# A change to a kernel

A Trainium2 kernel in raw Bass. Each change is traced through the code before it is run; then its result is given, and at the end why.

## The inputs

The reference program's inputs, by name, type and shape:

~~~text
L0_attn_x: float32 [2, 1024, 128]
L0_attn_Wq: float32 [128, 128]
L0_attn_bq: float32 [128]
L0_attn_Wk: float32 [128, 128]
L0_attn_bk: float32 [128]
L0_attn_Wv: float32 [128, 128]
L0_attn_bv: float32 [128]
L0_attn_Wo: float32 [128, 128]
L0_attn_bo: float32 [128]
L0_ffn_router_w: float32 [128, 8]
L0_ffn_router_b: float32 [8]
L0_ffn_expert_up: float32 [8, 512, 128]
L0_ffn_expert_down: float32 [8, 128, 512]
L1_attn_norm_w: float32 [128]
L1_attn_x_proj_w: float32 [136, 128]
L1_attn_dt_proj_w: float32 [128, 8]
L1_attn_dt_proj_b: float32 [128]
L1_attn_A_log: float32 [128, 64]
L1_attn_D: float32 [128]
L1_attn_out_proj_w: float32 [128, 128]
L1_ffn_w_router: float32 [128, 8]
L1_ffn_b_router: float32 [8]
L1_ffn_w1: float32 [8, 128, 256]
L1_ffn_b1: float32 [8, 256]
L1_ffn_w2: float32 [8, 256, 128]
L1_ffn_b2: float32 [8, 128]
~~~

## The kernel

This version passes the check below. Parts that the changes do not touch are left out, as marked.

~~~python
from contextlib import ExitStack
import numpy as np
import concourse.bass as bass
from concourse import mybir
ACT = mybir.ActivationFunctionType
ALU = mybir.AluOpType
AX = mybir.AxisListType
F32 = mybir.dt.float32
F32R = mybir.dt.float32r
BF16 = mybir.dt.bfloat16
I32 = mybir.dt.int32
U32 = mybir.dt.uint32
P = 128
D = 128
B, S = 2, 1024
T = B * S
NT = T // P
TB = 512
NTB = T // TB
TPB = TB // P
# ... lines 21 to 24 left out
H, HD = 16, 8
HG = 4
HR = 64
HP = P // HR
# ... lines 29 to 34 left out
SCALE = HD ** -0.5
MASKED = -1e30
STATE = 64
RANK = 8
CHUNK = 64
# ... lines 40 to 42 left out
TU = 4
TC = 8
NC = NSTEP // TC
NUN = NSTEP // TU
W = NM * D
HALF = W // 2
RG = 4
KR = 12
RUNS = ((0, 3), (3, 2), (5, 1))
DG = 10
NDG = -(-D // DG)
DBK = 512 // (NM * TU)
BKU = D // DBK
NPART = 3
YP = 2
TI = 4
NI = NSTEP // TI
# ... lines 60 to 63 left out
NTL = HT + E - 1
TOP = 2
NTG = TOP * HT + E - 1
LOADS = ((0, 2), (2, 7), (7, NTL))
STORES = ((0, 5), (5, 10), (10, 13), (13, NTL))
# ... lines 69 to 72 left out
GMOVE = 16 * TOP * HT
GKEEP = (16, 16)
# ... lines 75 to 83 stand in the diff
    with ExitStack() as ctx:
        def sb(name, shape, dt=F32):
            return ctx.enter_context(nc.sbuf_tensor(name, shape, dt))
# ... lines 87 to 91 left out
        xnT = sb("xnT", [P, T])
        ident = sb("ident", [P, P])
        stats = sb("stats", [P, TPB, 6])
        mv = sb("mv", [P, TPB, 2])
        veps = sb("veps", [P, NT])
        eps = sb("eps", [P, 1])
# ... lines 98 to 104 left out
        wqkv = sb("wqkv", [P, 3 * D])
        bqkv = sb("bqkv", [P, 3 * D])
# ... lines 107 to 112 stand in the diff
        osum = sb("osum", [P, 4, HG, 1])
        xpw = sb("xpw", [P, RANK + 2 * STATE])
        xpb = sb("xpb", [P, 3 * STATE])
        dtw = sb("dtw", [RANK, D])
        dtb = sb("dtb", [P, 1])
# ... lines 118 to 120 left out
        alog = sb("alog", [P, STATE])
        apart = sb("apart", [P, NPART, STATE], BF16)
# ... lines 123 to 202 left out
        rot = carve(2 * T + P)
        rotv = rot[:, 0:2 * T].rearrange("p (c i d) -> p c i d", c=2, d=D)
# ... lines 205 to 209 left out
        dts0 = carve(NDG * NM * TC // 2)
        decayf = [carve(TU * W) for _ in range(2)]
        hsf = [carve(W) for _ in range(3)]
# ... lines 213 to 216 left out
        usf = [stage_b[:, n * TI * 4 * D:(n + 1) * TI * 4 * D] for n in (0, 2)]
        bsf = [stage_b[:, n * TI * 4 * P:(n + 1) * TI * 4 * P] for n in (1, 3)]
        us = [f.rearrange("p (t m d) -> p t m d", m=4, d=D) for f in usf]
        bs = [f.rearrange("p (t m n) -> p t m n", m=4, n=P) for f in bsf]
        dts1 = xn[:].rearrange("p i d -> p (i d)")[:, 0:NDG * NM * TC // 2]
# ... lines 222 to 234 stand in the diff
        first_in = sem("first_in")
        x1_in = sem("x1_in")
# ... lines 237 to 247 left out
        stored = sem("stored")
        u_out = sem("u_out")
        dt0_out = sem("dt0_out")
        b_out = sem("b_out")
# ... lines 252 to 267 left out
        def at_least(e, s, v):
            if not (isinstance(v, int) and v <= 0):
                e.wait_ge(s, v)
# ... lines 271 to 274 left out
        ys_in = [sem("ys_in0"), sem("ys_in1")]
# ... lines 276 to 323 left out
        def relu_tasks(st, nxt):
            t = lambda w, g: (st, w, g)
            if st is relus[0]:
                before = []
                between = [(gelus[1], "gadd", 1)] + rows_of(st, 1) + [t(w, 1) for w in ROUTED]
                between += [t("add", n) for n in range(HT)] + rows_of(nxt, 0) + [(nxt, "rms", 0)]
# ... lines 330 to 339 left out
        AT = {k: sem(f"att_{k}") for k in (
            "qkv_done", "qkv_copied", "qkv_taken", "rotated",
            "causal_ready", "pads_ready", "parts", "unit_split", "v_placed", "q_turned0", "q_turned1", "k_turned0", "k_turned1", "returned",
            "returned_copied", "s_done", "max_done", "max_part", "negmax_ready",
            "st_done", "exp_done", "cut", "pv_done", "o_copied", "o_turned", "o_summed", "o_normed", "ctxT_turned", "ctxT_ready",
# ... lines 345 to 352 stand in the diff
        s_blocks = [(h, group, w)
# ... lines 354 to 393 left out
        after = [gelus[1]]
# ... lines 395 to 429 left out
        def _(sp):
# ... lines 431 to 499 left out
            def relu_tiles(st):
# ... lines 501 to 506 left out
                def put(b, stores):
                    for i0, i1 in stores:
                        sp.wait_ge(RT["y_copied"], (st["half"] + b) * NTL + i1)
                        sp.dma_start(scratch[f"ys{b}"][i0 * P:i1 * P, :].rearrange("(i p) d -> p i d", p=P), yt[:, b, i0:i1, :]
                                     ).then_inc(ys_in[b], 16)
# ... lines 512 to 521 left out
            if "scan" in stage_of:
                sp.wait_ge(apart_step, 5)
                sp.dma_start(scratch["ap"].rearrange("a d n -> d a n"), apart[:]).then_inc(stored, 16)
                sp.wait_ge(stored, 16)
                sp.wait_ge(SC["zeroed"], 2)
                for c0, na in RUNS:
                    for dg in range(DG):
                        for b in range(B):
                            r0 = KR * dg + 2 * c0 + b
                            sp.dma_start(aw[r0:r0 + 2 * na - 1:2, dg::DG, b * STATE:(b + 1) * STATE],
                                         scratch["ap"][NPART - na:NPART, dg::DG, :]).then_inc(aw_in, 16)
                def fetch_inputs(k):
                    for r in range(RG):
                        m2, hh = r // 2, r % 2
                        for c0, na in RUNS:
                            rows = slice(32 * r + 2 * c0, 32 * r + 2 * c0 + 2 * na)
                            for to, name, a0, landed in ((usf, "u", 0, u_in), (bsf, "b", NPART - na, b_in)):
                                of = scratch[name][m2, TI * k:TI * (k + 1), a0:a0 + na, :, hh, :]
                                sp.dma_start(to[k % 2][rows].rearrange("p (t n) -> p t n", t=TI),
                                             of.rearrange("t a b n -> (a b) t n")).then_inc(landed[k % 2], 16)
                def fetch_dt(k):
                    for dg in range(DG):
                        ng = len(range(dg, D, DG))
                        for c0, na in RUNS:
                            r0 = KR * dg + 2 * c0
# ... lines 547 to 577 stand in the diff
                fetch_dt(1)
                for k in range(2, NI):
                    sp.wait_ge(SC["in_done"], 3 * TI * (k - 1))
                    fetch_inputs(k)
# ... lines 582 to 590 left out
            for b in range(B):
# ... lines 592 to 598 stand in the diff
        def task_tensor(e, st, what, g):
# ... lines 600 to 602 left out
            elif what == "turn":
# ... lines 604 to 608 left out
                if bank == 0:
                    e.wait_ge(AT["proj_added"], NTB // B)
                for j in range(TPB):
                    at = xn_flat[:, bass.ds(xn_at(st, g) + j * P, P)]
                    mm = e.transpose(ps[:, bank, j * P:(j + 1) * P], at, ident[:])
                mm.then_inc(LN["tp_done"], 1)
            elif what == "glogits":
                q, bank = st["ghalf"] + g, route_bank(st, g)
                e.wait_ge(LN["xnT_ready"], st["turn"] + NTB // B * (g + 1))
                if bank == 7:
                    at_least(e, GT["slots_ready"], q)
# ... lines 620 to 623 left out
            elif what == "gcount":
# ... lines 625 to 628 left out
                to = ps[:, route_bank(st, g), HT * E:(2 * HT + 1) * E]
# ... lines 630 to 645 left out
            elif what == "rcount":
# ... lines 647 to 649 left out
                to = ps[:, 7, HT * E:(2 * HT + 1) * E]
# ... lines 651 to 783 left out
        def unit_tensor(e, items, u, par, first):
            for what, k, n in items:
# ... lines 786 to 832 left out
                elif what == "pv":
# ... lines 834 to 843 left out
                    for h in range(HG):
                        mm = e.matmul(ps[32 * h:32 * h + 32, 6 + half, q0:512], vpad[:, vp, j, h, :],
                                      probT[:, n % 2, h, 0:w], start=(j == 0), stop=(w == P),
                                      skip_group_check=True)
# ... lines 848 to 869 left out
        def context(e, g):
            for j in range(TPB):
                mm = e.transpose(ps[:, g % 2, j * P:(j + 1) * P], ctxv[:, TPB * g + j, :], ident[:])
            mm.then_inc(AT["ctxT_turned"], 1)
        def project(e, g, bank):
            e.wait_ge(AT["ctxT_ready"], g + 1)
            for j in range(TPB):
                i = TPB * g + j
                mm = e.matmul(ps[:, bank, j * P:(j + 1) * P], xnT[:, i * P:(i + 1) * P], wo[:], start=True, stop=True)
            mm.then_inc(AT["proj_done"], 1)
        def attention_tensor(e):
# ... lines 881 to 886 left out
            for g in range(EARLY, NTB):
                e.wait_ge(AT["proj_added"], g - 1)
                if g == EARLY:
                    e.wait_ge(GT["slots_ready"], after[0]["ghalf"] + 1)
# ... lines 891 to 904 stand in the diff
            u, q = unit_of(n)
            k, th = u * TU // TC, u % (TC // TU)
# ... lines 907 to 910 left out
            for j in range(DBK):
                d = q * DBK + j
                nk = KR * min(DG, D - d // DG * DG)
                of = dts[k % 2][0:nk, d // DG, :].rearrange("p (m t) -> p m t", t=TC)
                mm = e.matmul(ps[:, 4 + n % 2, j * 64:(j + 1) * 64], aw[0:nk, d, :],
                              of[:, :, th * TU:(th + 1) * TU], start=True, stop=True)
            mm.then_inc(SC["spread_done"], 1)
        def inputs(e, t, banks):
            k = t // TI
            if t % TI == 0 and 0 in banks:
                e.wait_ge(u_in[k % 2], 16 * RG * len(RUNS) * (k // 2 + 1))
                e.wait_ge(b_in[k % 2], 16 * RG * len(RUNS) * (k // 2 + 1))
            for mm_ in range(4):
                for r in banks:
                    rows = slice(32 * r, 32 * r + KR)
# ... lines 926 to 929 left out
        def state_out(e, t):
# ... lines 931 to 935 left out
            for mh in range(4):
                for ml in range(4):
                    m = 4 * mh + ml
                    mm = e.matmul(ps[32 * ml:32 * ml + 32, 6 + u % 2, 0:D], cz[:, u % 2, ml, (4 * mh + t4) * 32:(4 * mh + t4 + 1) * 32],
                                  hsf[t % 3][:, m * D:(m + 1) * D], start=(t4 == 0 and mh == 0),
                                  stop=(t4 == 3 and mh == 3), skip_group_check=True)
            mm.then_inc(SC["y_done"], 1)
        def state_turn(e, u):
            e.wait_ge(SC["y_copied"], u + 1)
            e.transpose(ps[:, 6 + u % 2, D:2 * D], ysb, ident[:]).then_inc(SC["y_turned"], 1)
        def scan_tensor(e):
            def turn_rows(g):
                if g >= 2:
                    e.wait_ge(SC["xd_ready"], g + 1)
                e.wait_ge(SC["xr_ready"], TPB * (g + 1))
                for j in range(TPB):
                    mm = e.transpose(ps[:, g, j * P:(j + 1) * P], xr[:, TPB * g + j, :], ident[:])
                mm.then_inc(SC["xr_turned"], 1)
            def low_rank(g):
                e.wait_ge(SC["xrT_ready"], g + 1)
                e.matmul(ps[0:RANK, g, :], xpw[:, 0:RANK], ut[:, g * TB:(g + 1) * TB],
                         start=True, stop=True).then_inc(SC["lo_done"], 1)
            def steps_of(g):
                e.wait_ge(SC["loT_ready"], g + 1)
                e.matmul(ps[:, g, :], dtw[:], loT[:, g % 2, :], start=True, stop=True).then_inc(SC["dt_done"], 1)
            def rows_b(g):
# ... lines 962 to 979 stand in the diff
                mm.then_inc(SC["xn_turned"], 1)
# ... lines 981 to 987 stand in the diff
                mm.then_inc(SC["skip_done"], 1)
            def turn_u(g):
                e.wait_ge(SC["u_ready"], g + 1)
                for j in range(TPB):
                    mm = e.transpose(ps[:, g, j * P:(j + 1) * P], ut[:, (TPB * g + j) * P:(TPB * g + j + 1) * P], ident[:])
                mm.then_inc(SC["u_turned"], 1)
            turn_rows(0)
            turn_rows(1)
            low_rank(0)
            low_rank(1)
            steps_of(0)
            steps_of(1)
            rows_b(0)
            rows_b(1)
            turn_norm(0)
# ... lines 1003 to 1030 stand in the diff
            inputs(e, 0, (0, 1))
            inputs(e, 0, (2, 3))
# ... lines 1033 to 1073 left out
        def _(e):
            e.wait_ge(first_in, 16 * 3)
            run_stages(e, attention_tensor, scan_tensor, gelu_mixture_tensor, relu_mixture_tensor)
        def task_scalar(e, st, what, g):
            if what == "rms":
                e.wait_ge(SC["rms_ready"], g + 1)
                half = slice(g * HT, (g + 1) * HT)
                e.activation(std[:, half], veps[:, half], ACT.Sqrt).then_inc(SC["rms_std"], 1)
            elif what == "stats":
                e.wait_ge(LN["var_ready"], st["norm"] + g + 1)
                e.activation(std[:, 0:TPB], mv[:, 0:TPB, 1], ACT.Sqrt, bias=eps[:, 0:1]).then_inc(LN["std_ready"], 1)
            elif what == "turn":
                e.wait_ge(LN["tp_done"], st["turn"] + g + 1)
                bank = task_bank(st, what, g)
                e.copy(xnT[:, bass.ts(g, TB)], ps[:, bank, :]).then_inc(LN["xnT_ready"], 1)
            elif what == "gweights":
                q = st["ghalf"] + g
                e.wait_ge(GT["shifted"], q + 1)
                e.activation(gshift[:, g], gshift[:, g], ACT.Exp).then_inc(GT["exp_done"], 1)
            elif what == "rweights":
                q = st["half"] + g
                e.wait_ge(RT["shifted"], q + 1)
                at_least(e, RT["slots_ready"], q + 1)
                e.activation(shifted8[:, g], shifted8[:, g], ACT.Exp).then_inc(RT["exp_done"], 1)
# ... lines 1098 to 1131 left out
        def relu_mixture_scalar(e, st, nxt):
# ... lines 1133 to 1136 left out
            for first, last in runs:
# ... lines 1138 to 1140 left out
                for s in range(first, last + 3):
# ... lines 1142 to 1146 left out
                    if first + 2 <= s <= last + 1:
# ... lines 1148 to 1154 left out
                        for c in range(nf):
                            a = e.activation(hT[:, n2 % 2, c, :], ps[:, 2 + n2 % 2, c * P:(c + 1) * P], ACT.Relu,
                                             bias=b1c[:, bass.ds(ex, 1), c:c + 1].rearrange("p e c -> p (e c)"))
# ... lines 1158 to 1160 left out
        def unit_scalar(e, items, u, par, first):
            for what, k, n in items:
# ... lines 1163 to 1168 left out
                elif what == "st":
# ... lines 1170 to 1176 left out
                    e.activation(probT[:, m % 2, 2 * pair:2 * pair + 2, 0:w],
                                 ps[:, 2 + 2 * pair:4 + 2 * pair, 0:w], ACT.Exp,
                                 scale=SCALE).then_inc(AT["exp_done"], 1)
                elif what == "ctx":
                    e.wait_ge(AT["ctxT_turned"], n + 1)
                    e.copy(xnT[:, n * TB:(n + 1) * TB], ps[:, n % 2, :]).then_inc(AT["ctxT_ready"], 1)
# ... lines 1183 to 1189 left out
                elif what == "ocopy":
                    e.wait_ge(AT["pv_done"], NST * v + (4, NST)[n] + 2)
                    e.copy(oT[:, n, :], ps[:, 6 + n, :]).then_inc(AT["o_copied"], 1)
        def take_qkv(e):
            for i in range(ST_, NT):
                e.wait_ge(AT["qkv_done"], i + 1)
                e.copy(qk[:, i].rearrange("p c d -> p (c d)"), ps[:, qkv_bank(i), 0:2 * D]).then_inc(AT["qkv_taken"], 1)
                e.copy(vall[:, i, :], ps[:, qkv_bank(i), 2 * D:3 * D]).then_inc(AT["qkv_taken"], 1)
        def attention_scalar(e):
# ... lines 1199 to 1204 left out
            for g in range(EARLY, NTB):
                e.wait_ge(AT["ctxT_turned"], g + 1)
                e.copy(xnT[:, g * TB:(g + 1) * TB], ps[:, g % 2, :]).then_inc(AT["ctxT_ready"], 1)
        def decay_bank(e, n):
            u, q = unit_of(n)
            d0 = q * DBK
# ... lines 1211 to 1217 stand in the diff
                e.wait_ge(SC["pool_multiplied"], YP * (TU * (u - 1) - 1))
            e.wait_ge(SC["spread_done"], n + 1)
            to = decayf[u % 2].rearrange("p (t m d) -> p t m d", t=TU, d=D)[:, :, :, d0:d0 + DBK]
# ... lines 1221 to 1226 stand in the diff
                rows = slice(64 * b, 64 * b + 64)
                to = cz[rows, u % 2, :, 16 * b:16 * b + 15 * 33 + 1:33].rearrange("p l (h t) -> p l h t", t=TU)
                of = cT[rows].rearrange("p (h l t) -> p l h t", h=4, l=4)[:, :, :, u * TU:(u + 1) * TU]
                e.copy(to, of).then_inc(SC["c_placed"], 1)
        def state_copy(e, u):
# ... lines 1232 to 1234 left out
            e.copy(ysb, ps[:, 6 + u % 2, 0:D]).then_inc(SC["y_copied"], 1)
        def state_place(e, u):
            e.wait_ge(SC["y_turned"], u + 1)
            to = yT.rearrange("p (b h l m t) -> p b m h l t", b=B, h=2, l=4, m=2)
            of = ps[:, 6 + u % 2, D:2 * D].rearrange("p (l b m h t) -> p b m h l t", l=4, b=B, m=2, h=2)
            for b in range(B):
                for m2 in range(2):
                    ins = e.copy(to[:, b, m2, :, :, u * TU:(u + 1) * TU], of[:, b, m2])
            ins.then_inc(SC["yT_ready"], 1)
        def scan_scalar(e):
            st = stage_of["scan"]
            def rows_copy(g):
                e.wait_ge(SC["xr_turned"], g + 1)
                e.copy(ut[:, g * TB:(g + 1) * TB], ps[:, g, :]).then_inc(SC["xrT_ready"], 1)
            def low_copy(g):
                e.wait_ge(SC["lo_done"], g + 1)
# ... lines 1251 to 1345 stand in the diff
            for t in range(NSTEP):
                todo = [n for n in range(ahead, ahead + (5 if t < 4 else 4)) if n < NUN * BKU]
# ... lines 1348 to 1360 left out
        @block.scalar
# ... lines 1362 to 1367 stand in the diff
            return flat[:, bass.ds(at, ST_ * D)].rearrange("p (i d) -> p i d", d=D)[:, :, 0:HG * HD].rearrange(
                "p i (h c) -> p i h c", h=HG)
        def split_heads(e, finish, u, par, at, which):
            full = {c: heads(rot, at + c * T) for c in which}
            if 0 in which:
                e.memset(qpad[:, par, :, :, AT_MAX:AT_MAX + 3], 0.0)
            for a in range(3):
                for c in which:
                    for n in (Q_PARTS, K_PARTS)[c][a]:
                        ins = e.tensor_copy(pads[c][:, par, :, :, n:n + HD], full[c] if a == 0 else rests[c])
                finish(ins)
                if a < 2:
                    for c in which:
                        n = (Q_PARTS, K_PARTS)[c][a][0]
                        ins = e.tensor_tensor(rests[c], full[c] if a == 0 else rests[c],
                                              pads[c][:, par, :, :, n:n + HD], ALU.subtract)
                    finish(ins)
        def rotate(e, then, b):
            half = D // 2
            t1 = qzf[:, 2 * S:2 * S + ST_ * half].rearrange("p (i f) -> p i f", f=half)
# ... lines 1388 to 1397 left out
        def _(e):
            def pool_chain(ins):
                pool_steps[0] += 1
                ins.then_inc(pool_step, 1)
# ... lines 1402 to 1438 left out
            def attention_pool(e):
# ... lines 1440 to 1454 left out
                for a in range(NPART):
                    e.tensor_copy(apart[:, NPART - 1 - a, :], alog[:]).then_inc(apart_step, 1)
                    if a < NPART - 1:
                        e.wait_ge(apart_step, 2 * a + 1)
                        e.tensor_tensor(alog[:], alog[:], apart[:, NPART - 1 - a, :], ALU.subtract).then_inc(apart_step, 1)
# ... lines 1460 to 1462 left out
                        pool_unit(u, par, at)
# ... lines 1464 to 1480 stand in the diff
                        cols = slice(HALF + n * 512, HALF + (n + 1) * 512)
# ... lines 1482 to 1488 left out
                        e.tensor_tensor(hsf[t % 3][:, cols], decayf[u % 2][:, t4 * W + cols.start:t4 * W + cols.stop],
                                        hsf[(t - 1) % 3][:, cols], ALU.mult).then_inc(SC["pool_multiplied"], 1)
            def clear_pads():
                for words in padf:
                    ins = e.memset(words, 0.0)
                ins.then_inc(AT["pads_ready"], 1)
# ... lines 1495 to 1499 left out
            def bias_parts():
                b2r, bias = b2p[0:NPART].rearrange("p e d -> p (e d)"), b2w.rearrange("p i d -> p (i d)")
# ... lines 1502 to 1561 left out
        def _(e):
            def link(ins):
                chained[0] += 1
                ins.then_inc(chain, 1)
                e.wait_ge(chain, chained[0])
# ... lines 1567 to 1786 left out
            def unit_vector(items, u, par, at, first):
                for what, k, n in items:
# ... lines 1789 to 1823 left out
                    elif what == "oturn":
# ... lines 1825 to 1827 left out
                        ins = e.reciprocal(osum[:], o[:, :, :, HD:HD + 1])
# ... lines 1829 to 1848 left out
            def add_input(t, n):
                banks, cols = ((slice(0, 2), slice(0, HALF)), (2, slice(HALF, HALF + 512)), (3, slice(HALF + 512, W)))[n]
                e.wait_ge(SC["in_done"], 3 * t + n + 1)
                of = ps[:, banks, :].rearrange("p a b -> p (a b)") if n == 0 else ps[:, banks, :]
                to = hsf[t % 3][:, cols]
                if t == 0:
                    e.tensor_copy(to, of).then_inc(SC["added"], 1)
# ... lines 1856 to 1860 left out
                e.tensor_tensor(to, to, of, ALU.add).then_inc(SC["added"], 1)
            def decay_state(t):
# ... lines 1863 to 1870 left out
                e.tensor_tensor(hsf[t % 3][:, 0:HALF], decayf[u % 2][:, t4 * W:t4 * W + HALF], hsf[(t - 1) % 3][:, 0:HALF],
                                ALU.mult).then_inc(SC["multiplied"], 1)
            def scan_vector(e):
                st = stage_of["scan"]
                parts = [slice(g * TB, (g + 1) * TB) for g in range(NTB)]
# ... lines 1876 to 1896 stand in the diff
                    e.wait_ge(SC["bc_done"], BCS.index(("c", 1 if g < 2 else 3)) + 1)
                    e.wait_ge(SC["dt_ready"], g + 1)
                    e.tensor_tensor(ut[:, parts[g]], zt[:, parts[g]], ut[:, parts[g]], ALU.mult).then_inc(SC["u_ready"], 1)
                def skip_add(g):
                    e.wait_ge(SC["skip_done"], g + 1)
# ... lines 1902 to 1915 stand in the diff
                    task_vector(st, "xr", i)
# ... lines 1917 to 1947 stand in the diff
                    add_input(0, n)
# ... lines 1949 to 1955 left out
                for g in range(NTB):
                    e.wait_ge(SC["proj_done"], g + 1)
                    xs = xf[:, g * TB:(g + 1) * TB]
                    e.tensor_tensor(xs, xs, ps[:, g, :], ALU.add).then_inc(SC["proj_added"], 1)
                e.wait_ge(SC["proj_added"], NTB)
            e.wait_ge(first_in, 16 * 3)
            run_stages(e, attention_vector, scan_vector, gelu_mixture_vector, relu_mixture_vector)
def constants():
# ... lines 1964 to 1966 left out
    angle = np.arange(S, dtype=np.float32)[:, None] * freq[None, :].astype(np.float32)
# ... lines 1968 to 1977 left out
def kernel(**inputs):
# ... lines 1979 to 2010 left out
    scratch = {k: nc.dram_tensor(f"{k}_parts", v, BF16, kind="Internal").ap() for k, v in shapes.items()}
    scratch.update({f"{k}{b}": nc.dram_tensor(f"{k}{b}_rows", (NTG * P, D), F32, kind="Internal").ap()
# ... lines 2013 to 2016 left out
~~~

## The check

Each version is built for the chip and then run in the instruction-level simulator with its race detector on. The run must end, and the outputs must be finite and agree with the reference within bounds. A version can fail by a data race, a semaphore race, a deadlock, NaN or inf, wrong values, a read of memory that it has not written, or a refusal by the build. The simulator fills memory that was never written with NaN and refuses most reads of bytes that still belong to an earlier tile.

## Change 1, to the kernel above

~~~diff
--- before.py
+++ after.py
@@ -75,9 +75,11 @@
 KEEP = (26, 18, 10)
 EDGE = (5, 3)
 HANDED = 34
-DT_CASTS = ((0, 0), (0, 1), (1, 0), (1, 1), (0, 2), (0, 3), (1, 2), (1, 3), (2, 0), (2, 1), (2, 2), (2, 3))
+DT_CASTS = ((0, 0), (0, 1), (1, 0), (1, 1), (2, 0), (2, 1), (0, 2), (0, 3), (1, 2), (1, 3), (2, 2), (2, 3))
 U_CASTS = ((0, 0), (0, 1), (1, 0), (1, 1), (2, 0), (2, 1), (0, 2), (0, 3), (1, 2), (1, 3), (2, 2), (2, 3))
-RESTS = ((0, 0), (0, 1), (1, 0), (1, 1), (0, 2), (0, 3), (1, 2), (1, 3))
+B_CASTS = U_CASTS
+U_RESTS = ((0, 0), (0, 1), (1, 0), (1, 1), (0, 2), (0, 3), (1, 2), (1, 3))
+DT_RESTS = ((0, 0), (0, 1), (1, 0), (1, 1), (0, 2), (0, 3), (1, 2), (1, 3))
 BCS = (("b", 0), ("b", 1), ("c", 0), ("c", 1), ("b", 2), ("b", 3), ("c", 2), ("c", 3))
 B2_STEPS = 9
 def build(nc, t_in, scratch, out):
@@ -107,6 +109,8 @@
         wo = sb("wo", [P, D])
         bo = sb("bo", [P, D])
         identb = sb("identb", [P, P], BF16)
+        minus_b = sb("minus_b", [P, P], BF16)
+        spare = sb("spare", [P, 1])
         maxima = sb("maxima", [P, ST_, HG, 2])
         maxf = maxima[:].rearrange("p i h t -> p (i h t)")
         negmax = sb("negmax", [P, ST_, HG])
@@ -222,13 +226,11 @@
         dts = [f.bitcast(BF16).rearrange("p (g n) -> p g n", g=NDG) for f in (dts0, dts1)]
         ut = xnT[:]
         yT = xnT[:]
-        zt, xd, _, soft = [decayf[0][:, n * T:(n + 1) * T] for n in range(4)]
+        zt, soft, xd = hsf[0], decayf[1][:, 3 * T:4 * T], decayf[0][:, 3 * T:4 * T]
         xr = zt.rearrange("p (i d) -> p i d", d=D)
         loT = arena[:, top[0] - W // 2:top[0]][0:RANK].rearrange("p (k t) -> p k t", k=2)
         uparts, bparts = [decayf[1][:, n * NPART * T // 2:(n + 1) * NPART * T // 2].bitcast(BF16).rearrange(
             "p (a n) -> p a n", a=NPART) for n in range(2)]
-        urest = decayf[1][:, NPART * T:NPART * T + T]
-        bfull = hsf[0]
         dtparts = arena[:, top[0] - 2 * W:top[0] - 2 * W + NPART * T // 2].bitcast(BF16).rearrange(
             "p (k a b n) -> p k a b n", k=NC, a=NPART, b=B)
         ps = ctx.enter_context(nc.psum_tensor("ps", [P, 8, 512], F32))
@@ -345,8 +347,8 @@
             "proj_done", "proj_added")}
         SC = {k: sem(f"scan_{k}") for k in (
             "rms_ready", "rms_std", "xr_ready", "xr_turned", "xrT_ready", "xn_turned", "xd_ready",
-            "zeroed", "lo_done", "loT_ready", "dt_done", "bc_done", "bf_ready", "cT_ready", "z_added", "z_ready",
-            "exp_ready", "ln_ready", "dt_ready", "u_ready", "u_turned", "u_cast", "u_rest", "b_step", "b_split", "dt_cast", "dt_rest", "skip_done", "prep_done",
+            "zeroed", "lo_done", "loT_ready", "dt_done", "bc_done", "b_rest", "cT_ready", "z_added", "z_ready",
+            "exp_ready", "ln_ready", "dt_ready", "u_ready", "u_turned", "u_cast", "u_rest", "b_cast", "dt0_cast", "dt_cast", "dt_rest", "skip_done", "prep_done",
             "spread_done", "decay_ready", "in_done", "added", "multiplied", "pool_multiplied", "c_placed", "y_done",
             "y_copied", "y_turned", "yT_ready", "proj_done", "proj_added")}
         block = ctx.enter_context(nc.Block())
@@ -547,31 +549,35 @@
                             sp.dma_start(dts[k % 2][r0:r0 + 2 * na, 0:ng, :],
                                          scratch["dt"][dg::DG, k, 0:2 * na, :].rearrange("g r n -> r g n")
                                          ).then_inc(dt_in[k % 2], 16)
-                sp.wait_ge(SC["b_split"], NTB)
-                sp.dma_start(scratch["b"].rearrange("m t a b h n -> (m t) a (b h n)"), bparts).then_inc(b_out, 16)
-                sp.wait_ge(SC["dt_cast"], NPART * NTB)
+                sp.wait_ge(SC["b_cast"], NPART * NTB)
+                for m2 in range(2):
+                    sp.dma_start(scratch["b"][m2, 0:TI].rearrange("t a b h n -> t a (b h n)"),
+                                 bparts[m2 * CHUNK:m2 * CHUNK + TI]).then_inc(stored, 16)
+                sp.wait_ge(SC["dt0_cast"], B)
                 for c0, na in RUNS:
                     sp.dma_start(scratch["dt0"][:, 2 * c0:2 * c0 + 2 * na, :],
                                  dtparts[:, 0, 0:na].rearrange("p a b n -> p (a b) n")).then_inc(dt0_out, 16)
-                sp.wait_ge(SC["u_cast"], NPART * NTB)
-                for m2 in range(2):
-                    sp.dma_start(scratch["u"][m2, 0:TI].rearrange("t a b h n -> t a (b h n)"),
-                                 uparts[m2 * CHUNK:m2 * CHUNK + TI]).then_inc(stored, 16)
                 sp.wait_ge(dt0_out, 16 * len(RUNS))
                 full = D // DG
                 sp.dma_start(dts[0][0:DG * KR, 0:full, :],
                              scratch["dt0"][0:full * DG].rearrange("(g d) r n -> (d r) g n", d=DG)).then_inc(dt_in[0], 16)
                 sp.dma_start(dts[0][0:(D - full * DG) * KR, full, :],
                              scratch["dt0"][full * DG:D].rearrange("d r n -> (d r) n")).then_inc(dt_in[0], 16)
+                sp.wait_ge(SC["u_cast"], NPART * NTB)
+                for m2 in range(2):
+                    sp.dma_start(scratch["u"][m2, 0:TI].rearrange("t a b h n -> t a (b h n)"),
+                                 uparts[m2 * CHUNK:m2 * CHUNK + TI]).then_inc(stored, 16)
+                sp.wait_ge(stored, 16 * 5)
+                fetch_inputs(0)
+                sp.wait_ge(SC["dt_cast"], NPART * NTB)
                 sp.dma_start(scratch["dt"].rearrange("d k r n -> d (k r n)"),
                              dtparts.rearrange("p k a b n -> p (k a b n)")).then_inc(dt_out, 16)
-                sp.wait_ge(b_out, 16)
-                sp.wait_ge(stored, 16 * 3)
-                fetch_inputs(0)
-                for m2 in range(2):
-                    sp.dma_start(scratch["u"][m2, TI:CHUNK].rearrange("t a b h n -> t a (b h n)"),
-                                 uparts[m2 * CHUNK + TI:(m2 + 1) * CHUNK]).then_inc(u_out, 16)
+                for name, parts, landed in (("u", uparts, u_out), ("b", bparts, b_out)):
+                    for m2 in range(2):
+                        sp.dma_start(scratch[name][m2, TI:CHUNK].rearrange("t a b h n -> t a (b h n)"),
+                                     parts[m2 * CHUNK + TI:(m2 + 1) * CHUNK]).then_inc(landed, 16)
                 sp.wait_ge(u_out, 16 * 2)
+                sp.wait_ge(b_out, 16 * 2)
                 fetch_inputs(1)
                 sp.wait_ge(dt_out, 16)
                 sp.wait_ge(SC["xn_turned"], NTB)
@@ -592,7 +598,7 @@
                 sp.wait_ge(RT["added"], (relus[-1]["half"] + b + 1) * HT)
                 sp.dma_start(out.rearrange("(i p) d -> p i d", p=P)[:, b * HT:(b + 1) * HT, :], x[:, b * HT:(b + 1) * HT, :]
                              ).then_inc(stored, 16)
-            sp.wait_ge(stored, 16 * (3 + B))
+            sp.wait_ge(stored, 16 * (5 + B))
         xn_flat = xn[:].rearrange("p i d -> p (i d)")
         def xn_at(st, g):
             return g * TB if st["kind"] in ("scan", 0, 1) else 0
@@ -891,14 +897,21 @@
                 context(e, g)
             for g in range(EARLY, NTB):
                 project(e, g, 2 + g)
+        def c_bank(g):
+            return 2 + g if g < 2 else 6 + g % 2
         def xd_bank(g):
             return 6 + g if g < 2 else g
         def dt_piece(a, g, m2):
             of = (soft if a else zt)[:, g * TB:(g + 1) * TB].rearrange("p (l m k t) -> p m k l t", l=4, m=2, t=TC)
-            return of[:, m2]
+            return of[:, m2, 1:]
         def dt_part(a, g, m2):
             j0 = m2 * 8 + g % 2 * 4
-            return dtparts[:, :, a, g // 2, j0 * TC:(j0 + 4) * TC].rearrange("p k (l t) -> p k l t", t=TC)
+            return dtparts[:, 1:, a, g // 2, j0 * TC:(j0 + 4) * TC].rearrange("p k (l t) -> p k l t", t=TC)
+        def dt0_piece(a, b):
+            of = (soft if a else zt)[:, b * S:(b + 1) * S].rearrange("p (j m k t) -> p m k j t", j=8, m=2, t=TC)
+            return of[:, :, 0]
+        def dt0_part(a, b):
+            return dtparts[:, 0, a, b, :].rearrange("p (m j t) -> p m j t", m=2, t=TC)
         def unit_of(bank):
             return bank // BKU, bank % BKU
         def spread_bank(e, n):
@@ -962,18 +975,29 @@
                 if g == 0:
                     e.wait_ge(RT["y_copied"], (relus[0]["half"] + B) * NTL)
                 if g >= 2:
-                    e.wait_ge(SC["cT_ready"], g - 1)
+                    e.wait_ge(SC["b_cast"], NPART * 2)
                 for i in range(TPB * g, TPB * (g + 1)):
                     half = STATE * (1 - i // 8)
                     mm = e.matmul(ps[:, 4 + g % 2, i % TPB * P:(i % TPB + 1) * P], ut[:, i * P:(i + 1) * P],
                                   xpb[:, half:half + P], start=True, stop=True)
                 mm.then_inc(SC["bc_done"], 1)
             def rows_c(g):
-                e.wait_ge(SC["bf_ready"], g + 1)
+                if g >= 2:
+                    e.wait_ge(SC["prep_done"], g - 1)
                 b = g // 2
-                e.matmul(ps[64 * b:64 * b + 64, 4 + g % 2, :], xpw[:, RANK + STATE:RANK + 2 * STATE],
+                e.matmul(ps[64 * b:64 * b + 64, c_bank(g), :], xpw[:, RANK + STATE:RANK + 2 * STATE],
                          ut[:, g * TB:(g + 1) * TB], start=True, stop=True).then_inc(SC["bc_done"], 1)
+            def b_rest(a, g):
+                e.wait_ge(SC["b_cast"], B_CASTS.index((a, g)) + 1)
+                e.matmul(ps[:, 4 + g % 2, :], minus_b[:], bparts[:, NPART - 1 - a, g * TB:(g + 1) * TB],
+                         start=False, stop=True, skip_group_check=True).then_inc(SC["b_rest"], 1)
+            def u_rest(a, g):
+                e.wait_ge(SC["u_cast"], U_CASTS.index((a, g)) + 1)
+                e.matmul(ps[:, g, :], minus_b[:], uparts[:, a, g * TB:(g + 1) * TB],
+                         start=False, stop=True, skip_group_check=True).then_inc(SC["u_rest"], 1)
             def turn_norm(g):
+                if g >= 2:
+                    e.wait_ge(SC["cT_ready"], g - 1)
                 e.wait_ge(LN["xn_ready"], stage_of["scan"]["norm"] + g + 1)
                 for j in range(TPB):
                     mm = e.transpose(ps[:, xd_bank(g), j * P:(j + 1) * P], xn[:, TPB * g + j, :], ident[:])
@@ -981,7 +1005,7 @@
             def skip(g):
                 e.wait_ge(SC["xd_ready"], g + 1)
                 if g >= 2:
-                    e.wait_ge(SC["prep_done"], g - 1)
+                    e.wait_ge(SC["cT_ready"], g + 1)
                 for i in range(TPB * g, TPB * (g + 1)):
                     mm = e.matmul(ps[:, 6 + g % 2, i % TPB * P:(i % TPB + 1) * P], xd[:, i * P:(i + 1) * P], opw[:],
                                   start=True, stop=True)
@@ -1003,28 +1027,43 @@
             turn_norm(1)
             rows_c(0)
             rows_c(1)
+            b_rest(0, 0)
+            b_rest(0, 1)
             skip(0)
             skip(1)
+            b_rest(1, 0)
+            b_rest(1, 1)
+            turn_u(0)
+            turn_u(1)
+            u_rest(0, 0)
+            u_rest(0, 1)
             turn_norm(2)
+            u_rest(1, 0)
+            u_rest(1, 1)
             turn_norm(3)
             turn_rows(2)
             turn_rows(3)
             low_rank(2)
             low_rank(3)
+            steps_of(2)
+            steps_of(3)
             rows_b(2)
-            steps_of(2)
             rows_b(3)
-            steps_of(3)
-            turn_u(0)
-            turn_u(1)
             rows_c(2)
             rows_c(3)
-            skip(2)
-            skip(3)
+            b_rest(0, 2)
+            b_rest(0, 3)
+            b_rest(1, 2)
+            b_rest(1, 3)
             turn_u(2)
             turn_u(3)
+            u_rest(0, 2)
+            u_rest(0, 3)
+            skip(2)
+            u_rest(1, 2)
+            u_rest(1, 3)
+            skip(3)
             e.wait_ge(aw_in, 16 * DG * len(RUNS) * B)
-            e.wait_ge(SC["cT_ready"], NTB)
             for n in range(BKU):
                 spread_bank(e, n)
             e.wait_ge(SC["prep_done"], NTB)
@@ -1211,7 +1250,7 @@
             if q == 0 and u == 0:
                 e.wait_ge(SC["skip_done"], NTB)
             if q == 0 and u == 1:
-                e.wait_ge(b_out, 16)
+                e.wait_ge(b_out, 16 * 2)
                 e.wait_ge(u_out, 16 * 2)
             if q == 0 and u >= 2:
                 e.wait_ge(SC["multiplied"], TU * (u - 1) - 1)
@@ -1221,6 +1260,8 @@
             e.activation(to, ps[:, 4 + n % 2, :].rearrange("p (d m t) -> p t m d", d=DBK, t=TU), ACT.Exp,
                          scale=-1.0).then_inc(SC["decay_ready"], 1)
         def place_c(e, u):
+            if u == 0:
+                e.wait_ge(SC["cT_ready"], NTB)
             if u >= 2:
                 e.wait_ge(SC["y_done"], TU * (u - 1))
             for b in range(B):
@@ -1251,95 +1292,106 @@
                 if g >= 2:
                     e.wait_ge(SC["dt_done"], g - 1)
                 e.copy(loT[:, g % 2, :], ps[0:RANK, g, :]).then_inc(SC["loT_ready"], 1)
+            def soft_size(g):
+                e.wait_ge(SC["dt_done"], g + 1)
+                e.activation(soft[:, g * TB:(g + 1) * TB], ps[:, g, :], ACT.Abs, bias=dtb[:, 0:1]).then_inc(SC["z_ready"], 1)
             def soft_exp(g):
                 sl = soft[:, g * TB:(g + 1) * TB]
                 e.wait_ge(SC["z_ready"], g + 1)
                 e.activation(sl, sl, ACT.Exp, scale=-1.0).then_inc(SC["exp_ready"], 1)
+            def log_set():
+                e.activation(spare[:], eps[:], ACT.Ln)
             def log_plus(g):
                 sl = soft[:, g * TB:(g + 1) * TB]
                 e.wait_ge(SC["exp_ready"], g + 1)
                 e.activation(sl, sl, ACT.Ln, bias=1.0).then_inc(SC["ln_ready"], 1)
-            def b_copy(g):
+            def b_cast(a, g):
                 e.wait_ge(SC["bc_done"], BCS.index(("b", g)) + 1)
-                e.copy(bfull[:, g * TB:(g + 1) * TB], ps[:, 4 + g % 2, :]).then_inc(SC["bf_ready"], 1)
+                at_least(e, SC["b_rest"], U_RESTS.index((a - 1, g)) + 1 if a else 0)
+                e.copy(bparts[:, NPART - 1 - a, g * TB:(g + 1) * TB], ps[:, 4 + g % 2, :]).then_inc(SC["b_cast"], 1)
             def c_copy(g):
                 e.wait_ge(SC["bc_done"], BCS.index(("c", g)) + 1)
                 rows, h = slice(64 * (g // 2), 64 * (g // 2) + 64), g % 2
                 to = cT[rows].rearrange("p (m h l t) -> p h m l t", m=2, h=2, l=4)
-                e.copy(to[:, h], ps[rows, 4 + h, :].rearrange("p (l m t) -> p m l t", l=4, m=2)).then_inc(SC["cT_ready"], 1)
+                e.copy(to[:, h], ps[rows, c_bank(g), :].rearrange("p (l m t) -> p m l t", l=4, m=2)).then_inc(SC["cT_ready"], 1)
             def skip_copy(g):
                 e.wait_ge(SC["xn_turned"], g + 1)
-                if g == 0:
-                    e.wait_ge(ys_in[1], 16 * len(STORES))
                 e.activation(xd[:, g * TB:(g + 1) * TB], ps[:, xd_bank(g), :], ACT.Copy,
                              scale=dskip[:, 0:1]).then_inc(SC["xd_ready"], 1)
             def dt_cast(a, g):
-                e.wait_ge(SC["dt_rest" if a else "dt_ready"], RESTS.index((a - 1, g)) + 1 if a else g + 1)
+                e.wait_ge(SC["dt_rest" if a else "dt_ready"], DT_RESTS.index((a - 1, g)) + 1 if a else g + 1)
                 e.copy(dt_part(a, g, 0), dt_piece(a, g, 0))
                 e.copy(dt_part(a, g, 1), dt_piece(a, g, 1)).then_inc(SC["dt_cast"], 1)
             def u_cast(a, g):
-                e.wait_ge(SC["u_rest" if a else "u_turned"], RESTS.index((a - 1, g)) + 1 if a else g + 1)
-                of = ps[:, g, :] if a == 0 else urest[:, g * TB:(g + 1) * TB]
-                e.copy(uparts[:, a, g * TB:(g + 1) * TB], of).then_inc(SC["u_cast"], 1)
+                e.wait_ge(SC["u_turned"], g + 1)
+                at_least(e, SC["u_rest"], U_RESTS.index((a - 1, g)) + 1 if a else 0)
+                e.copy(uparts[:, a, g * TB:(g + 1) * TB], ps[:, g, :]).then_inc(SC["u_cast"], 1)
+            log_set()
             rows_copy(0)
             rows_copy(1)
             low_copy(0)
             low_copy(1)
-            b_copy(0)
-            b_copy(1)
+            soft_size(0)
+            soft_size(1)
             soft_exp(0)
             soft_exp(1)
             log_plus(0)
             log_plus(1)
+            b_cast(0, 0)
+            b_cast(0, 1)
             skip_copy(0)
             skip_copy(1)
             c_copy(0)
             c_copy(1)
+            b_cast(1, 0)
+            b_cast(1, 1)
+            u_cast(0, 0)
+            u_cast(0, 1)
+            b_cast(2, 0)
+            b_cast(2, 1)
             task_scalar(e, st, "stats", 2)
+            u_cast(1, 0)
+            u_cast(1, 1)
             task_scalar(e, st, "stats", 3)
-            task_scalar(e, st, "rms", 1)
             dt_cast(0, 0)
             dt_cast(0, 1)
+            task_scalar(e, st, "rms", 1)
+            log_set()
+            u_cast(2, 0)
+            u_cast(2, 1)
             skip_copy(2)
             skip_copy(3)
             rows_copy(2)
             rows_copy(3)
             low_copy(2)
             low_copy(3)
-            b_copy(2)
-            b_copy(3)
             dt_cast(1, 0)
             dt_cast(1, 1)
+            soft_size(2)
+            soft_size(3)
             soft_exp(2)
             soft_exp(3)
             log_plus(2)
             log_plus(3)
-            u_cast(0, 0)
-            u_cast(0, 1)
-            dt_cast(0, 2)
-            dt_cast(0, 3)
             c_copy(2)
             c_copy(3)
-            dt_cast(1, 2)
-            dt_cast(1, 3)
-            u_cast(1, 0)
-            u_cast(1, 1)
             dt_cast(2, 0)
             dt_cast(2, 1)
-            dt_cast(2, 2)
-            dt_cast(2, 3)
-            u_cast(2, 0)
-            u_cast(2, 1)
-            u_cast(0, 2)
-            u_cast(0, 3)
-            u_cast(1, 2)
-            u_cast(1, 3)
-            u_cast(2, 2)
-            u_cast(2, 3)
-            e.wait_ge(SC["cT_ready"], NTB)
             e.wait_ge(SC["zeroed"], 1)
             place_c(e, 0)
             place_c(e, 1)
+            dt_cast(0, 2)
+            dt_cast(0, 3)
+            u_cast(0, 2)
+            u_cast(0, 3)
+            dt_cast(1, 2)
+            u_cast(1, 2)
+            u_cast(1, 3)
+            dt_cast(1, 3)
+            u_cast(2, 2)
+            u_cast(2, 3)
+            dt_cast(2, 2)
+            dt_cast(2, 3)
             ahead = BKU
             for n in range(BKU):
                 decay_bank(e, n)
@@ -1362,6 +1414,7 @@
         def _(e):
             e.wait_ge(first_in, 16 * 3)
             e.wait_ge(pool_step, 1)
+            e.activation(minus_b[:], ident[:], ACT.Copy, scale=-1.0)
             e.copy(identb[:], ident[:]).then_inc(identb_ready, 1)
             run_stages(e, attention_scalar, scan_scalar, gelu_mixture_scalar, relu_mixture_scalar)
         def heads(flat, at):
@@ -1464,17 +1517,6 @@
                 pool_go.engine = e
                 units(pool_go)
             def scan_pool(e):
-                for g in range(NTB):
-                    part = slice(g * TB, (g + 1) * TB)
-                    e.wait_ge(SC["bf_ready"], g + 1)
-                    for a in range(NPART):
-                        e.tensor_copy(bparts[:, NPART - 1 - a, part], bfull[:, part]
-                                      ).then_inc(SC["b_split" if a == NPART - 1 else "b_step"], 1)
-                        if a < NPART - 1:
-                            e.wait_ge(SC["b_step"], 4 * g + 2 * a + 1)
-                            e.tensor_tensor(bfull[:, part], bfull[:, part], bparts[:, NPART - 1 - a, part],
-                                            ALU.subtract).then_inc(SC["b_step"], 1)
-                            e.wait_ge(SC["b_step"], 4 * g + 2 * a + 2)
                 for t in range(1, NSTEP):
                     u, t4 = t // TU, t % TU
                     for n in range(YP):
@@ -1876,21 +1918,25 @@
                 def z_add(g):
                     e.wait_ge(SC["dt_done"], g + 1)
                     e.tensor_scalar(zt[:, parts[g]], ps[:, g, :], dtb[:, 0:1], None, ALU.add).then_inc(SC["z_added"], 1)
-                def z_size(g):
-                    e.wait_ge(SC["z_added"], g + 1)
-                    e.scalar_tensor_tensor(out=soft[:, parts[g]], in0=zt[:, parts[g]], scalar=-1.0, in1=zt[:, parts[g]],
-                                           op0=ALU.mult, op1=ALU.max).then_inc(SC["z_ready"], 1)
+                def dt_first(b):
+                    for a in range(NPART):
+                        ins = e.tensor_copy(dt0_part(a, b), dt0_piece(a, b))
+                        if a < NPART - 1:
+                            link(ins)
+                            link(e.tensor_tensor(dt0_piece(1, b), dt0_piece(a, b), dt0_part(a, b), ALU.subtract))
+                    ins.then_inc(SC["dt0_cast"], 1)
+                def b_cast(a, g):
+                    e.wait_ge(SC["bc_done"], BCS.index(("b", g)) + 1)
+                    at_least(e, SC["b_rest"], U_RESTS.index((a - 1, g)) + 1 if a else 0)
+                    e.tensor_copy(bparts[:, NPART - 1 - a, parts[g]], ps[:, 4 + g % 2, :]).then_inc(SC["b_cast"], 1)
                 def dt_rest(n, g):
                     e.wait_ge(SC["dt_cast"], DT_CASTS.index((n, g)) + 1)
                     for m2 in range(2):
                         ins = e.tensor_tensor(dt_piece(1, g, m2), dt_piece(n, g, m2), dt_part(n, g, m2), ALU.subtract)
                     ins.then_inc(SC["dt_rest"], 1)
-                def u_rest(n, g):
-                    e.wait_ge(SC["u_cast"], U_CASTS.index((n, g)) + 1)
-                    of = ps[:, g, :] if n == 0 else urest[:, parts[g]]
-                    e.tensor_tensor(urest[:, parts[g]], of, uparts[:, n, parts[g]], ALU.subtract).then_inc(SC["u_rest"], 1)
                 def dt_sum(g):
                     e.wait_ge(SC["ln_ready"], g + 1)
+                    e.wait_ge(SC["z_added"], g + 1)
                     e.scalar_tensor_tensor(out=zt[:, parts[g]], in0=zt[:, parts[g]], scalar=0.0, in1=soft[:, parts[g]],
                                            op0=ALU.max, op1=ALU.add).then_inc(SC["dt_ready"], 1)
                 def u_product(g):
@@ -1902,14 +1948,15 @@
                     e.tensor_tensor(xf[:, parts[g]], xf[:, parts[g]], ps[:, 6 + g % 2, :], ALU.add).then_inc(SC["prep_done"], 1)
                 z_add(0)
                 z_add(1)
-                z_size(0)
-                z_size(1)
+                dt_sum(0)
+                dt_sum(1)
+                u_product(0)
+                u_product(1)
+                dt_first(0)
                 add_half(relus[0])
                 task_vector(st, "stats", 2)
-                dt_sum(0)
                 task_vector(st, "norm", 2)
                 task_vector(st, "stats", 3)
-                dt_sum(1)
                 task_vector(st, "norm", 3)
                 task_vector(st, "rms", 1)
                 for i in range(HT, NT):
@@ -1917,31 +1964,26 @@
                 skip_add(0)
                 skip_add(1)
                 dt_rest(0, 0)
-                u_product(0)
                 dt_rest(0, 1)
-                u_product(1)
                 z_add(2)
                 z_add(3)
-                z_size(2)
-                z_size(3)
                 dt_rest(1, 0)
                 dt_rest(1, 1)
+                b_cast(0, 2)
+                b_cast(0, 3)
+                b_cast(1, 2)
+                b_cast(1, 3)
                 dt_sum(2)
                 dt_sum(3)
-                u_rest(0, 0)
-                u_rest(0, 1)
+                dt_first(1)
+                u_product(2)
+                u_product(3)
+                b_cast(2, 2)
+                b_cast(2, 3)
                 dt_rest(0, 2)
-                u_product(2)
                 dt_rest(0, 3)
-                u_product(3)
-                u_rest(1, 0)
-                u_rest(1, 1)
                 dt_rest(1, 2)
                 dt_rest(1, 3)
-                u_rest(0, 2)
-                u_rest(0, 3)
-                u_rest(1, 2)
-                u_rest(1, 3)
                 skip_add(2)
                 skip_add(3)
                 for n in range(3):
~~~

### Trace

1. The diff, hunk by hunk.
 - Constants: `DT_CASTS` reordered; `B_CASTS`, `U_RESTS` and `DT_RESTS` added.
 - Buffers: `minus_b` [P,P] bf16 and `spare` [P,1] added; `zt` moves to `hsf[0]`, `xd` to the last quarter of `decayf[0]`, `soft` to the last quarter of `decayf[1]`; `urest` and `bfull` go.
 - Semaphores: `b_rest`, `b_cast`, `dt0_cast` in; `bf_ready`, `b_step`, `b_split` out.
 - Sync queue: `b` is stored in a head (TI steps) and a tail, dt0 waits on `dt0_cast`, and `stored` counts 5.
 - TensorE: `c_bank`, split dt views, `b_rest` and `u_rest` matmuls accumulating into banks 4, 5 and 0 to 3, new order.
 - ScalarE: `soft_size`, `log_set`, `b_cast`, `u_cast` straight from PSUM, new order; `minus_b` is made at the start.
 - GpSimd: the b split is removed.
 - VectorE: `dt_first`, `b_cast` for g = 2, 3; `z_size` and `u_rest` removed.

2. Counts by index. ScalarE issues `u_cast` as (0,0),(0,1),(1,0),(1,1),(2,0),(2,1),(0,2),(0,3),(1,2),(1,3),(2,2),(2,3), which is `U_CASTS`. Its `dt_cast` order is (0,0) to (2,1) and then (0,2),(0,3),(1,2),(1,3),(2,2),(2,3), which is the new `DT_CASTS`. TensorE issues `u_rest` and `b_rest` in `U_RESTS` order, and VectorE issues `dt_rest` in `DT_RESTS` order. The indices agree.

3. Could increments of `b_cast` from two engines mix? ScalarE makes the first 6. VectorE's first waits for `BCS.index(("b", 2)) + 1` = 5 on `bc_done`, and `rows_b(2)` first waits `SC["b_cast"], NPART * 2` = 6. The two groups are ordered.

4. Does a cycle of waits form in the first half? `b_rest(0,0)` wants `b_cast` 1, which ScalarE reaches after `log_plus(1)`; that needs `soft_size`, hence `dt_done` 2, issued earlier on TensorE. `skip(0)` wants `xd_ready` 1, placed after `b_cast(0,1)`. `b_rest(1,0)` wants `b_cast` 3, needing `b_rest` 1. `turn_u(0)` wants `u_ready` 1, needing `dt_ready` and `bc_done` 4. `turn_norm(2)` wants norm 2, whose "stats" on ScalarE follows `b_cast(2,1)`, whose `b_rest(1,1)` precedes `turn_u(0)`. Then `turn_rows(2)` wants `xd_ready` 3, after `u_cast(2,1)`, which needs `u_rest(1,1)`, issued before `turn_norm(3)`. No cycle shows here.

5. Second half: `rows_b(2)` needs 6 casts, already made. `rows_c(2)` goes to bank 6 after `prep_done` 1, from `skip_add(0)`. `turn_u(2)` needs `u_product(2)`, which needs `bc_done` 8 and `dt_sum(2)`. VectorE's `b_cast(1,2)` precedes `dt_sum(2)` and needs `b_rest(0,2)`, issued before `turn_u(2)`. `skip(2)` needs `cT_ready` 3. All have an earlier producer.

6. New names and operands. `minus_b` is written by ScalarE ahead of its first `b_cast`; ScalarE is strict FIFO, and `b_rest` waits on that `b_cast`. It is bf16 and so is `bparts`, both [128 partitions], with 512 moving columns into one bank: legal sizes. `spare` is written and not read.

7. The dt pieces. `dt0_piece` takes k = 0 and `dt_piece` k from 1, so `dt_first` and `dt_cast`/`dt_rest` touch disjoint elements of `soft` and `dtparts`. `dt_first` orders its own steps with `link`. Sync takes dt0 after `dt0_cast` 2 and the whole of `dtparts` after `dt_cast` 12; the two sets are covered.

8. `soft_size(g)` and `z_add(g)` both wait only `dt_done` g+1 and both read `ps[:, g, :]`. Nothing orders ScalarE and VectorE there. The Trainium skill's PSUM page says that even two reads from different engines in one bank and quadrant collide on the chip. No bytes are written by either, so whether the race detector counts a pair of reads is not settled by the lines shown. This stays an open risk.

9. Moved buffers: `xr` and `zt` now share `hsf[0]`, and `skip_copy(0)` lost its wait on `ys_in[1]`. The arena's earlier tenants are in left-out lines, so this overlap cannot be decided. Within the stage, `add_input(0, n)` writes `hsf[0]` on VectorE after `dt_rest(0,3)`, which had waited for the last `dt_cast` reading `zt`; that reuse is ordered.

10. The accumulation itself. `rows_b(0)` writes bank 4 by four matmuls, i = 0 to 3, columns 0:128, 128:256, 256:384, 384:512, each with `start=True, stop=True`. Then `b_rest(0,0)` writes all 512 columns with `start=False`, meaning to leave b − p0. What bits does it find? By the PSUM page, a `first_mm` matmul clears has_written over the whole 2 KiB bank in the quadrants written, whichever columns it names, and then sets only its own columns. All four span 128 partitions, so each clears all four quadrants of bank 4.

11. By hand: after i = 0, columns 0:128 are set; i = 1 clears those and sets 128:256; after i = 3 only 384:512 are set. The data of 0:384 is still right, so `b_cast(0,0)` takes a correct p0. `b_rest(0,0)` then adds −p0 in 384:512, giving the remainder, and overwrites 0:384 with −p0, since those bits are clear. It sets all 512 bits.

12. Next, `b_cast(1,0)` stores −p0 as the second part in columns 0:384. `b_rest(1,0)` now accumulates: −p0 − (−p0) = 0, and `b_cast(2,0)` stores 0. The three parts sum to 0 in place of b for three tiles of every four. The same holds for bank 5 and for g = 2, 3, whose `rows_b` again uses four starts. `skip_group_check=True` silences a check only; it does not restore the bits.

13. `turn_u(g)` fills bank g with four fp32 transposes. The flag of `e.transpose` is not printed; if it starts a group, `u_rest` overwrites in the same way. The b side does not depend on that.

14. Do the wrong parts reach the result? `bparts` goes to `scratch["b"]`, `fetch_inputs` loads rows by `RUNS`, and `inputs` multiplies them into the state at each step. The values stay finite. A second part of size −p0 where about 2^-9 of p0 belongs cancels the leading term, far beyond a rounding bound.

15. Weighing: the overwrite in `b_rest(0, g)` happens on every schedule and raises no error, so the run should end with finite outputs that disagree. The read pair of step 8 and the arena reuse of step 9 are possible earlier stops but unproven. The forecast is wrong values, with a data race as the main alternative.

Verdict before the run: it gives wrong values (chance of passing: 18 in 100).

### Result

The version failed with a data race.

~~~text
PsumBankConflict: PSUM bank conflict (core 0): Activation READ(ps) and the earlier DVE READ(ps) both use PSUM bank 0, partitions 0-31, and nothing orders them: the earlier instruction is DVE instruction #1397 and engine Activation is only synchronized with DVE instructions through #1395.
Prior Instruction I-25002 : DVE TensorScalarPtr wait:S[scan_dt_done]>=1 out=[dt.float32@arena_set+29504:[[41984, 128], [1, 512]]] in=[dt.float32@ps_set:[[4096, 128], [1, 512]], dt.float32@dtb_set:[[1, 128], [1, 1]]] op0=AluOpType.add reverse0=False op1=AluOpType.bypass reverse1=False apply_transpose=False is_tensor_scalar_addr=False is_scalar_tensor_tensor=False is_tensor_tensor_scan=False negate_second_output=False  update:S[scan_z_added]++1
Current Instruction I-18666 : ACT Activation wait:S[scan_dt_done]>=1 out=[dt.float32@arena_set+27456:[[41984, 128], [1, 512]]] in=[dt.float32@ps_set:[[4096, 128], [1, 512]], dt.float32@dtb_set:[[1, 128], [1, 1]], 1, 0] func=ActivationFunctionType.Abs  update:S[scan_z_ready]++1
~~~

## Trying a fix

Step 8 found it: DVE #1397 is `z_add(0)`, the Activation read `soft_size(0)`, and Activation knows DVE only through #1395. `soft_size` needs `z_added`. Steps 10 to 13 need one start per bank. `dt_first(1)` also reads `dt_sum`'s output without its `dt_ready` wait.

~~~diff
--- before.py
+++ after.py
@@ -980,5 +980,5 @@
                     half = STATE * (1 - i // 8)
                     mm = e.matmul(ps[:, 4 + g % 2, i % TPB * P:(i % TPB + 1) * P], ut[:, i * P:(i + 1) * P],
-                                  xpb[:, half:half + P], start=True, stop=True)
+                                  xpb[:, half:half + P], start=(i % TPB == 0), stop=True, skip_group_check=True)
                 mm.then_inc(SC["bc_done"], 1)
             def rows_c(g):
@@ -1014,5 +1014,6 @@
                 e.wait_ge(SC["u_ready"], g + 1)
                 for j in range(TPB):
-                    mm = e.transpose(ps[:, g, j * P:(j + 1) * P], ut[:, (TPB * g + j) * P:(TPB * g + j + 1) * P], ident[:])
+                    mm = e.matmul(ps[:, g, j * P:(j + 1) * P], ut[:, (TPB * g + j) * P:(TPB * g + j + 1) * P], ident[:],
+                                  start=(j == 0), stop=True, skip_group_check=True)
                 mm.then_inc(SC["u_turned"], 1)
             turn_rows(0)
@@ -1295,4 +1296,5 @@
             def soft_size(g):
                 e.wait_ge(SC["dt_done"], g + 1)
+                e.wait_ge(SC["z_added"], g + 1)
                 e.activation(soft[:, g * TB:(g + 1) * TB], ps[:, g, :], ACT.Abs, bias=dtb[:, 0:1]).then_inc(SC["z_ready"], 1)
             def soft_exp(g):
@@ -1920,4 +1922,5 @@
                     e.tensor_scalar(zt[:, parts[g]], ps[:, g, :], dtb[:, 0:1], None, ALU.add).then_inc(SC["z_added"], 1)
                 def dt_first(b):
+                    e.wait_ge(SC["dt_ready"], NTB // B * (b + 1))
                     for a in range(NPART):
                         ins = e.tensor_copy(dt0_part(a, b), dt0_piece(a, b))
~~~

`z_add(g)` finishes before `soft_size(g)` reads bank g, and no `z_add` waits for that `soft_size`, so no cycle forms. One start per bank leaves all 512 columns set, so the remainders accumulate; the identity `matmul` makes the flag explicit for `turn_u`. The `dt_ready` counts 2 and 4 have earlier producers. The unprinted arena tenants of step 9 and the left-out waits of the scan remain the main risk, but a pass is likelier than not. Chance of passing: 66 in 100.

The patched version passed the check.

The run confirms that the four hunks together pass the check; the patched version was not run on a chip. The wait on `z_added` cures the reported pair and gives up the overlap of `z_add(g)` with `soft_size(g)`; the `dt_done` wait beside it is now redundant. A wait on `z_ready` in `z_add` would order the pair too. The start flags, the identity `matmul` and the `dt_ready` wait were not tested alone, so no run shows that any of them is needed.

## Why change 1 failed

The rule comes from the message and from the Trainium skill's PSUM page: accesses of two engines to one bank and quadrant need an order, reads against reads included. Before the change only VectorE read this bank for z, since `z_size` took `zt` from SBUF after `z_added`. On a chip, overlapping reads give `PSUM_COLLISION`, status 1004, and mostly wrong data for the readers.

The trace in hindsight. Step 8 found the pair and quoted both waits, then left it open because no bytes are written. The PSUM page it cited counts ScalarE-read with VectorE-read as a collision, and the result shows that the check stops on such a pair. Two engines released by one `dt_done` increment should have been ranked first, since `soft_size(0)` precedes every `b_rest`. Step 15 instead called it unproven and forecast a run that ends with wrong values.

Steps 10 to 12 found a second fault by the page's rule: four `start=True` matmuls leave only columns 384:512 set. No run shows its result, because the first run stopped earlier and the patched version has `start=(i % TPB == 0)`. Step 13's doubt on the transposes is removed there by a `matmul` with `start=(j == 0)`, also untested alone.

Step 7 closed `dt_first` with `link`, whose first wait comes only after `dt_first`'s first read of `zt`. For `dt_first(0)` the read of `zt`, written by `dt_sum`, is covered, since `u_product(1)` before it waits for `dt_ready` 2. `dt_first(1)` comes directly after `dt_sum(3)` with no wait for it on the same engine; the Trainium skill's VectorE page says that such a read is not safe without one. The patched version adds the wait on `dt_ready`; no run shows the effect of its absence.

To carry over. When a change makes a second engine read or write a PSUM bank, check that the two engines' accesses to that bank and quadrant are ordered with each other, reads included; a shared wait on the producing matmul does not order them with each other. When a later matmul with `start=False` is added to a bank, recount which columns the earlier starts left set.
